# A change to a kernel

A Trainium2 kernel in Tile for eight cores. Each change is traced through the code before it is run; then its result is given, and at the end why.

## The inputs

From the reference program:

~~~python
kernel_name = 'mk_prb_d1_jaxref_r2_31404b'
~~~

The reference program's inputs, by name, type and shape, before any split over the cores:

~~~text
L0_attn_x: bfloat16 [4, 1024, 1024]
L0_attn_Wq: bfloat16 [1024, 1024]
L0_attn_Wv: bfloat16 [1024, 1024]
L0_attn_Wg: bfloat16 [1024, 1024]
L0_attn_Wo: bfloat16 [1024, 1024]
L0_attn_beta: bfloat16 [16]
L0_attn_ln_g: bfloat16 [1024]
L0_attn_ln_b: bfloat16 [1024]
L0_ffn_router_w: bfloat16 [64, 1024]
L0_ffn_w1: bfloat16 [64, 384, 1024]
L0_ffn_v1: bfloat16 [64, 384, 1024]
L0_ffn_w2: bfloat16 [64, 384, 1024]
~~~

## The kernel

This version passes the check below.

~~~python
from concourse import mybir
import concourse.bass as bass
from concourse.libnrt import PhysicalAddress, get_dma_mask_from_physical, logical_to_physical_core_id
BF = mybir.dt.bfloat16
F32 = mybir.dt.float32
I32 = mybir.dt.int32
U32 = mybir.dt.uint32
ALU = mybir.AluOpType
ACT = mybir.ActivationFunctionType
AX = mybir.AxisListType
GROUP = [list(range(8))]
D = 1024
NT = 512
NE = 64
EL = 8
F = 384
KB = 1024
SA = 192
SB = 320
CUT = 2 * SA
EARLY = 4 * CUT
def input_shard_spec():
    e = (("core_a", "core_b", "hbm"), None, None)
    return {"L0_ffn_w1": e, "L0_ffn_v1": e, "L0_ffn_w2": e}
def send_to_rank0(tc, cc, sends):
    for arm in tc.SwitchCoreId([mybir.EngineType.Pool]):
        r = arm.logical % 8
        phys = [logical_to_physical_core_id(arm.logical - r + q, arm.node_id_4, trn_type="TRN2") for q in range(8)]
        masks = [get_dma_mask_from_physical(p, phys[0]) for p in phys]
        if r:
            pa = PhysicalAddress.from_phys(phys[0], node_id=arm.node_id_4)
            for sem, (_, parts) in zip(cc.sems, sends):
                for land, src in parts:
                    cc.remote_dma(land[:, r, :], src, remote_sem=sem, pid=pa.pnc, routing_id=pa.rid,
                                  dma_engine_mask=masks[r])
        else:
            cc.wait_entry_barrier(synchronizes=[land for land, _ in sends])
            total = sum(bin(m).count("1") for m in masks[1:])
            for sem, (land, parts) in zip(cc.sems, sends):
                cc.wait_inc(sem, total * len(parts), acquire=[land])
def kernel(tc, ins, outs):
    import contextlib
    nc = tc.nc
    out2d = outs[0].rearrange("b s d -> (b s) d")
    x2d = ins["L0_attn_x"].rearrange("b s d -> (b s) d")
    rw, w1, v1, w2 = (ins["L0_ffn_" + n] for n in ("router_w", "w1", "v1", "w2"))
    ET = mybir.EngineType
    dense = nc.dram_tensor("dense", [EARLY + 128, D], BF)
    sync_dep = mybir.DependencyInfo(mybir.DependencyClass.Sync, mybir.DependencyReason.DATA)
    def after(later, earlier):
        tc.add_manual_dep(later.ins, earlier.ins.name, sync_dep)
    loads = []
    def ld(dst, src, depth=2, transpose=False):
        i = (nc.sync.dma_start_transpose if transpose else nc.sync.dma_start)(dst, src)
        if depth and len(loads) >= depth:
            after(i, loads[-depth])
        loads.append(i)
        return i
    with contextlib.ExitStack() as st:
        big = st.enter_context(tc.sbuf_pool(name="big", bufs=1))
        cst = st.enter_context(tc.sbuf_pool(name="cst", bufs=1))
        tmp = st.enter_context(tc.sbuf_pool(name="tmp", bufs=2))
        psA = st.enter_context(tc.psum_pool(name="psA", bufs=4))
        psH = st.enter_context(tc.psum_pool(name="psH", bufs=2))
        st.enter_context(tc.manual_schedule(engines={ET.PE, ET.SP, ET.Pool, ET.DVE, ET.Activation}))
        def at(kb, shape, dt, name):
            return big.tile(shape, dt, name=name, offset=int(kb * KB))
        def ct(shape, dt, name):
            return cst.tile(shape, dt, name=name)
        def psa():
            return psA.tile([128, 512], F32, name="ps", tag="a")
        pid = nc.sync.partition_id()
        rowa = nc.sync.snap((pid // 2) * 1024 + (pid % 2) * SA)
        rowb = nc.sync.snap((pid // 2) * 1024 + CUT + (pid % 2) * SB)
        xtok = [at(104 + 2 * k, [128, D], BF, f"xtok{k}") for k in range(4)]
        ld(xtok[0][:], x2d[bass.ds(rowa, 128), :], depth=0)
        ld(xtok[1][0:64, :], x2d[bass.ds(rowa + 128, 64), :], depth=0)
        ld(xtok[1][64:128, :], x2d[bass.ds(rowb, 64), :], depth=0)
        ld(xtok[2][:], x2d[bass.ds(rowb + 64, 128), :], depth=0)
        ld(xtok[3][:], x2d[bass.ds(rowb + 192, 128), :], depth=0)
        rws = at(44, [64, D], BF, "rws")
        ld(rws[:], rw[:, :], depth=0)
        def load_w(n, kb, depth):
            t = at(kb, [128, 8, D], BF, "w" + n)
            i = [ld(t[:, 4 * hf:4 * hf + 4, :],
                    ins["L0_attn_W" + n][hf * 512:(hf + 1) * 512, :].rearrange("(c p) n -> p c n", p=128), depth)
                 for hf in range(2)]
            return t, i
        beta = ct([128, 8], BF, "beta")
        b2 = ins["L0_attn_beta"].rearrange("(c two) -> two c", two=2)
        for hh in range(2):
            ld(beta[hh * 64:(hh + 1) * 64, :], b2[hh:hh + 1, :].to_broadcast([64, 8]), depth=0)
        Wv, _ = load_w("v", 72, 0)
        Wg, _ = load_w("g", 88, 3)
        lngb = ct([128, 2, 8], BF, "lngb")
        for i, n in enumerate(("ln_g", "ln_b")):
            ld(lngb[:, i, :], ins["L0_attn_" + n].rearrange("(c p) -> p c", p=128), depth=3)
        zt = at(46, [128, 1024], BF, "zt")
        nc.vector.memset(zt[:], 0.0)
        ones = ct([128, 128], BF, "ones")
        nc.vector.memset(ones[:], 1.0)
        nhalf = ct([128, 1], F32, "nhalf")
        nc.vector.memset(nhalf[:], -0.5)
        mskb = ct([128, 2, NE], BF, "mskb")
        nc.vector.memset(mskb[:], 0.0)
        zflat = dense[:, :].rearrange("r d -> (r d)")
        zsize = [262144] * 6 + [131072]
        zoff = [sum(zsize[:i]) for i in range(len(zsize))]
        def zero(z, eng):
            n = zsize[z]
            return eng(zflat[zoff[z]:zoff[z] + n].rearrange("(p a f) -> p a f", p=128, f=1024),
                       zt[:].unsqueeze(1).to_broadcast([128, n // 131072, 1024]))
        warm = ct([128, 1], F32, "warm")
        nc.scalar.activation(warm[:], nhalf[:], ACT.Exp)
        pidg = nc.gpsimd.partition_id()
        ident = ct([128, 128], BF, "ident")
        nc.gpsimd.affine_select(out=ident[:], in_=ones[:], pattern=[[1, 128]], compare_op=ALU.is_equal, fill=0.0,
                                base=0, channel_multiplier=-1)
        tri = ct([128, 128], BF, "tri")
        nc.gpsimd.affine_select(out=tri[:], in_=ones[:], pattern=[[1, 128]], compare_op=ALU.is_gt, fill=0.0,
                                base=0, channel_multiplier=-1)
        iq = ct([128, 256], F32, "iq")
        nc.gpsimd.iota(iq[:], pattern=[[1, 256]], base=0, channel_multiplier=0, allow_small_or_imprecise_dtypes=True)
        ip = ct([128, 1], F32, "ip")
        nc.gpsimd.iota(ip[:], pattern=[[0, 1]], base=0, channel_multiplier=1, allow_small_or_imprecise_dtypes=True)
        RH = ct([128, EL, 68], BF, "RH")
        nc.gpsimd.tensor_copy(RH[:, :, 65], ip[:].to_broadcast([128, EL]))
        nc.gpsimd.memset(RH[:, :, 66:67], 1.0)
        rst = at(172, [128, EL, 32], F32, "rst")
        nc.gpsimd.memset(rst[:], 1.0)
        nc.gpsimd.memset(rst[:, :, 0:1], 0.0)
        ipi = ct([128, 1], I32, "ipi")
        nc.vector.tensor_copy(ipi[:], ip[:])
        plo = ct([128, 1], I32, "plo")
        nc.vector.tensor_single_scalar(plo[:], ipi[:], 7, op=ALU.bitwise_and)
        plf = ct([128, 1], F32, "plf")
        nc.vector.tensor_copy(plf[:], plo[:])
        jm = ct([128, 8], F32, "jm")
        nc.vector.tensor_scalar(jm[:], iq[:, :8], plf[:], None, op0=ALU.is_equal)
        phi = ct([128, 1], F32, "phi")
        nc.vector.tensor_tensor(phi[:], ip[:], plf[:], op=ALU.subtract)
        nc.vector.tensor_scalar(phi[:], phi[:], 0.125, 120.0, op0=ALU.mult, op1=ALU.add)
        selw = ct([128, 256], BF, "selw")
        nc.vector.tensor_scalar(selw[:], iq[:], phi[:], None, op0=ALU.is_equal)
        top = ct([128, 1], F32, "top")
        nc.vector.tensor_single_scalar(top[:], ip[:], 64.0, op=ALU.is_ge)
        sel1 = []
        for h in range(2):
            a, b = SA // 8 * h + 16, CUT // 8 + SB // 8 * h - 8
            nc.vector.tensor_single_scalar(phi[:], phi[:], float(a - (120 if h == 0 else SA // 8 * (h - 1) + 16)), op=ALU.add)
            ph_ = ct([128, 1], F32, f"ph{h}")
            nc.vector.scalar_tensor_tensor(ph_[:], top[:], float(b - a), phi[:], op0=ALU.mult, op1=ALU.add)
            sel1.append(ct([128, 128], BF, f"sel1{h}"))
            nc.vector.tensor_scalar(sel1[h][:], iq[:, :128], ph_[:], None, op0=ALU.is_equal)
        nc.vector.tensor_single_scalar(RH[:, :, 67], ip[:].to_broadcast([128, EL]), float(CUT // 8), op=ALU.is_ge)
        mv = ct([128, 4, 2], F32, "mv")
        rstd = ct([128, 4], F32, "rstd")
        xn = at(112, [128, 4, D], BF, "xn")
        xT = at(36, [128, 8, NT], BF, "xT")
        xnT = at(128, [128, 8, NT], BF, "xnT")
        rwT = ct([128, 8, NE], BF, "rwT")
        def transpose8(dst, src, copy, pool=None, tag="a"):
            pt = (pool or psA).tile([128, 8, 128], BF, name="pt" + tag, tag=tag)
            for c in range(8):
                nc.tensor.transpose(pt[:, c, :], src[:, c * 128:(c + 1) * 128], ident[:])
            copy(dst, pt[:])
        def raw_t(k):
            transpose8(xT[:, :, k * 128:(k + 1) * 128], xtok[k], nc.scalar.copy, psH, "hv"[k % 2])
        def norm_t(k, copy):
            transpose8(xnT[:, :, k * 128:(k + 1) * 128], xn[:, k, :], copy)
        def stats(k):
            stt = tmp.tile([128, 2, 6], F32, name="stt")
            for hf in range(2):
                nc.vector.bn_stats(stt[:, hf, :], xtok[k][:, hf * 512:(hf + 1) * 512])
            nc.vector.bn_aggr(mv[:, k, :], stt[:].rearrange("p a b -> p (a b)"))
            ve = tmp.tile([128, 1], F32, name="ve")
            nc.vector.tensor_scalar_add(ve[:], mv[:, k, 1:2], 1e-5)
            nc.gpsimd.tensor_tensor(rstd[:, k:k + 1], ve[:], nhalf[:, 0:1], op=ALU.pow)
        def normalise(k):
            nc.vector.tensor_scalar(xn[:, k, :], xtok[k][:], mv[:, k, 0:1], rstd[:, k:k + 1],
                                    op0=ALU.subtract, op1=ALU.mult)
        lam = ct([128, 8], F32, "lam")
        raw_t(0)
        stats(0)
        raw_t(1)
        stats(1)
        normalise(0)
        norm_t(0, nc.scalar.copy)
        raw_t(2)
        stats(2)
        normalise(1)
        norm_t(1, nc.scalar.copy)
        nc.scalar.activation(lam[:], beta[:], ACT.Exp, scale=-1.0)
        raw_t(3)
        stats(3)
        normalise(2)
        norm_t(2, nc.scalar.copy)
        normalise(3)
        norm_t(3, nc.vector.tensor_copy)
        pt = psA.tile([128, 8, 128], BF, name="pt", tag="a")
        for c in range(8):
            nc.tensor.transpose(pt[:, c, :NE], rws[:, c * 128:(c + 1) * 128], ident[:64, :64])
        nc.scalar.copy(rwT[:], pt[:, :, :NE])
        nc.vector.tensor_scalar_add(lam[:], lam[:], 1.0)
        nc.vector.reciprocal(lam[:], lam[:])
        lp32 = at(0, [128, 8, 256], F32, "lp32")
        nc.gpsimd.tensor_copy(lp32[:, :, 0], lam[:])
        w = 1
        while w < 256:
            nc.gpsimd.tensor_tensor(lp32[:, :, w:2 * w], lp32[:, :, 0:w],
                                    lp32[:, :, w - 1:w].to_broadcast([128, 8, w]), op=ALU.mult)
            w *= 2
        lampow = at(136, [128, 8, SB], BF, "lampow")
        lend = ct([128, 2, 8], F32, "lend")
        nc.gpsimd.tensor_copy(lend[:, 0, :], lp32[:, :, SA - 1])
        nc.gpsimd.tensor_tensor(lend[:, 1, :], lp32[:, :, 255], lp32[:, :, 63], op=ALU.mult)
        nc.gpsimd.tensor_tensor(lampow[:, :, 256:SB], lp32[:, :, 0:64],
                                lp32[:, :, 255:256].to_broadcast([128, 8, 64]), op=ALU.mult)
        y = at(141, [128, 8, NT], BF, "y")
        segs = ((0, SA), (SA, NT))
        vps = {}
        def v_mm(c, d0, d1):
            if c not in vps:
                vps[c] = psa()
            for d in range(d0, d1):
                nc.tensor.matmul(vps[c][:], lhsT=Wv[:, d, c * 128:(c + 1) * 128], rhs=xnT[:, d, :],
                                 start=d == 0, stop=d == 7)
        def scan(c):
            for a, z in segs:
                nc.vector.tensor_tensor_scan(y[:, c, a:z], lam[:, c:c + 1].to_broadcast([128, z - a]),
                                             vps[c][:, a:z], 0.0, op0=ALU.mult, op1=ALU.add)
        psr = psH.tile([128, 4, NE], F32, name="psr", tag="h")
        pss_ = psH.tile([128, 512], F32, name="pss_", tag="v")
        for c in range(2):
            v_mm(c, 0, 4)
        for c in range(8):
            nc.tensor.matmul(pss_[:, :NE], lhsT=ones[:], rhs=rwT[:, c, :], start=c == 0, stop=c == 7)
        srw = ct([128, NE], F32, "srw")
        nc.vector.tensor_copy(srw[:], pss_[:, :NE])
        for k in range(4):
            for c in range(8):
                nc.tensor.matmul(psr[:, k, :], lhsT=xT[:, c, k * 128:(k + 1) * 128], rhs=rwT[:, c, :],
                                 start=c == 0, stop=c == 7)
        for c in range(2):
            v_mm(c, 4, 8)
        for c in range(2, 4):
            v_mm(c, 0, 8)
        nm = ct([128, 4], F32, "nm")
        nc.vector.tensor_single_scalar(nm[:], mv[:, :, 0], -1.0, op=ALU.mult)
        lg = at(8, [128, 4, NE], F32, "lg")
        m8 = ct([128, 4, 8], F32, "m8")
        rep = at(9, [128, 4, NE], F32, "rep")
        msk = at(10, [128, 4, NE], F32, "msk")
        ex = at(11, [128, 4, NE], F32, "ex")
        bi = ct([128, 4], F32, "bi")
        sm = ct([128, 4], F32, "sm")
        for k in range(4):
            nc.vector.scalar_tensor_tensor(lg[:, k, :], srw[:], nm[:, k:k + 1], psr[:, k, :], op0=ALU.mult, op1=ALU.add)
        for k in range(4):
            nc.vector.max(m8[:, k, :], lg[:, k, :])
        nc.vector.scalar_tensor_tensor(bi[:], m8[:, :, 0], -1.0, rstd[:], op0=ALU.mult, op1=ALU.mult)
        for k in range(4):
            nc.scalar.activation(ex[:, k, :], lg[:, k, :], ACT.Exp, bias=bi[:, k:k + 1], scale=rstd[:, k:k + 1])
        for k in range(4):
            nc.vector.match_replace(rep[:, k, :], m8[:, k, :], lg[:, k, :], -3.0e38)
        nc.vector.tensor_tensor(msk[:], rep[:], lg[:], op=ALU.not_equal)
        nc.vector.tensor_tensor(ex[:], ex[:], msk[:], op=ALU.mult)
        nc.vector.tensor_reduce(sm[:], ex[:], axis=AX.X, op=ALU.add)
        nc.vector.reciprocal(sm[:], sm[:])
        for k in range(4):
            nc.vector.tensor_scalar(ex[:, k, :], ex[:, k, :], sm[:, k:k + 1], 1e-30, op0=ALU.mult, op1=ALU.max)
        Gs = ct([128, 8, 4, EL], BF, "Gs")
        nc.vector.tensor_tensor(Gs[:].rearrange("p s k e -> p k s e"), ex[:].rearrange("p k (s e) -> p k s e", s=8),
                                msk[:].rearrange("p k (s e) -> p k s e", s=8), op=ALU.mult)
        Gr = ct([128, 8, 4 * EL], BF, "Gr")
        with tc.collective(replica_groups=GROUP, shared_outs=[Gr[:]], sems=1) as cc:
            n = cc.remote_dma_broadcast_einops(Gr[:], Gs[:].rearrange("p s k e -> p s (k e)"), remote_sem=cc.sems[0],
                                               rearrange="R p S f -> S p R f")
            sent = cc.last_trigger
            cc.wait_inc(cc.sems[0], n, acquire=[Gr[:]])
        nc.scalar.copy(mskb[:, 0, :], msk[:, 0, :])
        nc.scalar.copy(mskb[0:64, 1, :], msk[0:64, 1, :])
        Wq, wq_i = load_w("q", 54, 2)
        after(wq_i[0], sent)
        ew = {}
        def load_e(e, transposes=True, rest=True):
            o = (e % 4) * 18
            if rest:
                ew[e, 2] = at(o + 12, [128, 3, D], BF, f"w2s{e}")
                ld(ew[e, 2][:], w2[e].rearrange("(a p) d -> p a d", p=128))
            if transposes:
                for i, (kb, src) in enumerate(((o, w1), (o + 6, v1))):
                    ew[e, i] = at(kb, [128, 8, F], BF, f"w{i}T{e}")
                    ld(ew[e, i][:], src[e], transpose=True)
        for z in range(7):
            zero(z, ld)
        load_e(0, transposes=False)
        load_e(1, transposes=False)
        gate = at(149, [128, 8, NT], BF, "gate")
        def gates(c):
            ps = psa()
            for d in range(8):
                nc.tensor.matmul(ps[:], lhsT=Wg[:, d, c * 128:(c + 1) * 128], rhs=xnT[:, d, :],
                                 start=d == 0, stop=d == 7)
            nc.scalar.activation(gate[:, c, :], ps[:], ACT.Silu)
        for c in range(8):
            scan(c)
            if c < 4:
                v_mm(c + 4, 0, 8)
        rg = at(48, [128, 8, 8, 32], BF, "rg")
        Grv = Gr[:].rearrange("p (b h) (k e) -> p k h b e", h=2, k=4)
        for j in range(8):
            o = [rg[:, h * 4:h * 4 + 4, j, :].rearrange("p k (b e) -> p k b e", b=4) for h in range(2)]
            for h in range(2):
                nc.scalar.activation(o[h], Grv[:, :, h, :, :], ACT.Copy, scale=jm[:, j:j + 1])
        nc.scalar.copy(lampow[:, :, 0:256], lp32[:])
        psG = psH.tile([128, 512], F32, name="psG", tag="h")
        for i, (h, k) in enumerate((h, k) for h in range(2) for k in range(4)):
            o = 120 - (SA // 8 * h if k == 0 else CUT // 8 + SB // 8 * h + 16 * k - 24)
            nc.tensor.matmul(psG[:, :256], lhsT=sel1[h][:] if k == 1 else selw[:, o:o + 128],
                             rhs=rg[:, h * 4 + k, :, :].rearrange("p j f -> p (j f)"), start=i == 0, stop=i == 7)
        ends = ct([128, 80], F32, "ends")
        nc.vector.tensor_copy(ends[:, 0:8], y[:, :, SA - 1])
        nc.vector.tensor_copy(ends[:, 8:16], y[:, :, NT - 1])
        ps = psa()
        for k in range(2):
            nc.tensor.matmul(ps[:, :NE], lhsT=ones[:], rhs=mskb[:, k, :], start=k == 0, stop=k == 1)
        nc.vector.tensor_copy(ends[:, 16:80], ps[:, :NE])
        eall = ct([128, 8, 80], F32, "eall")
        with tc.collective(replica_groups=GROUP, shared_outs=[eall[:]], sems=1) as cc:
            n = cc.remote_dma_broadcast_einops(eall[:], ends[:], remote_sem=cc.sems[0], repeat="R p f -> S p R f")
            cc.wait_inc(cc.sems[0], n, acquire=[eall[:]])
        Gt = at(52, [128, 32, EL], F32, "Gt")
        nc.vector.tensor_copy(Gt[:].rearrange("p j e -> p (j e)"), psG[:, :256])
        Ge = Gt[:].rearrange("p j e -> p e j")
        mk = at(53, [128, EL, 32], F32, "mk")
        nc.vector.tensor_single_scalar(mk[:], Ge, 0.0, op=ALU.is_gt)
        nc.scalar.copy(RH[:, :, 32:64], Ge)
        rel = at(171, [128, EL, 32], F32, "rel")
        nc.vector.tensor_tensor_scan(rel[:].rearrange("p e j -> p (e j)"), rst[:].rearrange("p e j -> p (e j)"),
                                     mk[:].rearrange("p e j -> p (e j)"), 0.0, op0=ALU.mult, op1=ALU.add)
        tot = ct([128, EL], BF, "tot")
        nc.vector.tensor_copy(tot[:], rel[:, :, 31])
        nc.scalar.copy(RH[:, :, 0:32], rel[:])
        ps = psa()
        nc.tensor.matmul(ps[:, :EL], lhsT=tri[:], rhs=tot[:], start=True, stop=True)
        gates(0)
        cpr = ct([128, EL], F32, "cpr")
        nc.vector.tensor_copy(cpr[:], ps[:, :EL])
        cin = ct([128, EL], F32, "cin")
        nc.vector.tensor_tensor(cin[:], cpr[:], tot[:], op=ALU.add)
        nc.vector.tensor_single_scalar(RH[:, :, 64], cpr[:], 200.0, op=ALU.min)
        ohb = at(8, [128, EL, 128], BF, "ohb")
        def onehot(e):
            oh = tmp.tile([128, 128], F32, name="oh")
            nc.vector.tensor_scalar(oh[:], iq[:, :128], cpr[:, e:e + 1], None, op0=ALU.is_ge)
            nc.vector.scalar_tensor_tensor(ohb[:, e, :], iq[:, :128], cin[:, e:e + 1], oh[:], op0=ALU.is_lt,
                                           op1=ALU.mult)
        slots = ct([128, EL, 68], F32, "slots")
        gates(1)
        for e in range(EL):
            onehot(e)
        gates(2)
        for hf in range(2):
            ps = psa()
            for e4 in range(4):
                e = hf * 4 + e4
                nc.tensor.matmul(ps[:, e4 * 68:(e4 + 1) * 68], lhsT=ohb[:, e, :], rhs=RH[:, e, :], start=True, stop=True)
            nc.vector.tensor_copy(slots[:, hf * 4:hf * 4 + 4, :].rearrange("p e f -> p (e f)"), ps[:, :272])
        qr = ct([128, EL], F32, "qr")
        nc.vector.tensor_tensor(qr[:], ip[:].to_broadcast([128, EL]), slots[:, :, 64], op=ALU.subtract)
        le = at(169, [128, EL, 32], F32, "le")
        nc.vector.tensor_tensor(le[:], slots[:, :, 0:32], qr[:].unsqueeze(2).to_broadcast([128, EL, 32]), op=ALU.is_le)
        cnt = ct([128, EL], F32, "cnt")
        nc.vector.tensor_reduce(cnt[:], le[:], axis=AX.X, op=ALU.add)
        ci = ct([128, EL], I32, "ci")
        nc.vector.tensor_copy(ci[:], cnt[:])
        cb = ct([128, EL], I32, "cb")
        nc.vector.tensor_single_scalar(cb[:], ci[:], 3, op=ALU.bitwise_and)
        bfl = ct([128, EL], F32, "bfl")
        nc.vector.tensor_copy(bfl[:], cb[:])
        xr = ct([128, EL], F32, "xr")
        nc.vector.tensor_tensor(xr[:], cnt[:], bfl[:], op=ALU.subtract)
        nc.vector.tensor_single_scalar(xr[:], xr[:], 0.25, op=ALU.mult)
        nc.vector.scalar_tensor_tensor(xr[:], slots[:, :, 65], 8.0, xr[:], op0=ALU.mult, op1=ALU.add)
        nc.vector.scalar_tensor_tensor(xr[:], bfl[:], 1024.0, xr[:], op0=ALU.mult, op1=ALU.add)
        xi = ct([128, EL], U32, "xi")
        nc.vector.tensor_copy(xi[:], xr[:])
        xgr, xgT = {}, {}
        def gather(e):
            xgr[e] = at(112 + 2 * e, [128, D], BF, f"xg{e}")
            nc.gpsimd.indirect_dma_start(out=xgr[e][:], out_offset=None, in_=x2d,
                                         in_offset=bass.IndirectOffsetOnAxis(ap=xi[:, e:e + 1], axis=0))
        rs_ = {}
        def token_stats(e):
            xg = xgr[e]
            st6 = tmp.tile([128, 2, 6], F32, name="st6")
            for hf in range(2):
                nc.vector.bn_stats(st6[:, hf, :], xg[:, hf * 512:(hf + 1) * 512])
            mv2 = tmp.tile([128, 2], F32, name="mv2")
            nc.vector.bn_aggr(mv2[:], st6[:].rearrange("p a b -> p (a b)"))
            ve = tmp.tile([128, 1], F32, name="ve")
            nc.vector.tensor_scalar_add(ve[:], mv2[:, 1:2], 1e-5)
            rs = tmp.tile([128, 1], F32, name="rs")
            nc.gpsimd.tensor_tensor(rs[:], ve[:], nhalf[:, 0:1], op=ALU.pow)
            rs_[e] = (mv2, rs)
        def token_norm(e):
            xg, (mv2, rs) = xgr[e], rs_[e]
            nb = tmp.tile([128, 1], F32, name="nb")
            nc.vector.scalar_tensor_tensor(nb[:], mv2[:, 0:1], -1.0, rs[:], op0=ALU.mult, op1=ALU.mult)
            nc.scalar.activation(xg[:], xg[:], ACT.Identity, bias=nb[:], scale=rs[:])
        def token_t(e):
            xgT[e] = at(157 + 2 * e, [128, 8, 128], BF, f"xgT{e}")
            transpose8(xgT[e][:], xgr[e], nc.scalar.copy)
        bsel = ct([128, 2, 16], F32, "bsel")
        par = nc.gpsimd.snap((pidg // 2) * 2)
        nc.gpsimd.tensor_copy(bsel[:], eall[:, bass.ds(par, 2), 0:16])
        hf_ = ct([128, 1], F32, "hf_")
        nc.gpsimd.tensor_copy(hf_[:], iq[:, bass.ds(pidg % 2, 1)])
        for e in range(EL):
            gather(e)
        S = [bsel[:, 0, 0:8]]
        for g, (cc_, o) in enumerate(((1, 0), (0, 8))):
            t = ct([128, 8], F32, f"S{g}")
            nc.vector.tensor_tensor(t[:], lend[:, g, :], S[-1], op=ALU.mult)
            nc.vector.tensor_tensor(t[:], t[:], bsel[:, cc_, o:o + 8], op=ALU.add)
            S.append(t[:])
        cry = ct([128, 2, 8], F32, "cry")
        nc.vector.tensor_scalar(cry[:, 0, :], S[0], hf_[:], None, op0=ALU.mult)
        dS = ct([128, 8], F32, "dS")
        nc.vector.tensor_tensor(dS[:], S[2], S[1], op=ALU.subtract)
        nc.vector.scalar_tensor_tensor(cry[:, 1, :], dS[:], hf_[:], S[1], op0=ALU.mult, op1=ALU.add)
        def carry(c):
            for g, (a, z) in enumerate(segs):
                nc.vector.scalar_tensor_tensor(y[:, c, a:z], lampow[:, c, 0:z - a], cry[:, g, c:c + 1], y[:, c, a:z],
                                               op0=ALU.mult, op1=ALU.add)
        for c in range(3, 8):
            gates(c)
        for c in range(8):
            carry(c)
        ye, hT = {}, {}
        def hidden(e):
            ph = psH.tile([128, 512], F32, name="ph", tag="h")
            pv = psH.tile([128, 512], F32, name="pv", tag="v")
            for i, pt in enumerate((ph, pv)):
                for a in range(3):
                    for d in range(8):
                        nc.tensor.matmul(pt[:, a * 128:(a + 1) * 128], lhsT=ew[e, i][:, d, a * 128:(a + 1) * 128],
                                         rhs=xgT[e][:, d, :], start=d == 0, stop=d == 7)
            sl = tmp.tile([128, F], BF, name="sl")
            nc.scalar.activation(sl[:], ph[:, :F], ACT.Silu)
            hT[e] = tmp.tile([128, F], BF, name="hT")
            nc.vector.tensor_tensor(hT[e][:], pv[:, :F], sl[:], op=ALU.mult)
        load_e(0, rest=False)
        load_e(1, rest=False)
        load_e(2)
        Wo, _ = load_w("o", 72, 2)
        pss = psH.tile([128, 512], F32, name="pss", tag="h")
        psq = psH.tile([128, 512], F32, name="psq", tag="v")
        y2s = {}
        acc = [at(173 + 2 * i, [128, NT], F32, f"acc{i}") for i in range(2)]
        accb = [at(177 + i, [128, NT], BF, f"accb{i}") for i in range(2)]
        def sums(c):
            for i, (t, p) in enumerate(((y[:, c, :], pss), (y2s[c][:], psq))):
                if c in (1, 2, 3, 4, 5):
                    nc.gpsimd.tensor_tensor(acc[i][:], (y[:, 0, :], y2s[0][:])[i] if c == 1 else acc[i][:], t, op=ALU.add)
                if c == 5:
                    nc.gpsimd.tensor_copy(accb[i][:], acc[i][:])
                if c > 5:
                    nc.tensor.matmul(p[:], lhsT=ones[:], rhs=t, start=c == 6, stop=False)
                if c == 7:
                    nc.tensor.matmul(p[:], lhsT=ones[:], rhs=accb[i][:], start=False, stop=True)
        for c in range(8):
            ps = psa()
            for d in range(8):
                nc.tensor.matmul(ps[:], lhsT=Wq[:, d, c * 128:(c + 1) * 128], rhs=xnT[:, d, :],
                                 start=d == 0, stop=d == 7)
            nc.vector.tensor_tensor(y[:, c, :], ps[:], y[:, c, :], op=ALU.mult)
            y2s[c] = tmp.tile([128, NT], BF, name="y2", tag="t3", bufs=3)
            nc.scalar.activation(y2s[c][:], y[:, c, :], ACT.Square)
            token_stats(c)
            if c >= 1:
                token_norm(c - 1)
                sums(c - 1)
            if c >= 2:
                token_t(c - 2)
            if c == 3:
                le2 = at(170, [128, EL, 32], F32, "le2")
                qr1 = ct([128, EL], F32, "qr1")
                nc.vector.tensor_scalar_add(qr1[:], qr[:], 1.0)
                nc.vector.tensor_tensor(le2[:], slots[:, :, 0:32], qr1[:].unsqueeze(2).to_broadcast([128, EL, 32]),
                                        op=ALU.is_equal)
                nc.vector.tensor_tensor(le2[:], le2[:], slots[:, :, 32:64], op=ALU.mult)
                wsl = ct([128, EL], F32, "wsl")
                nc.vector.tensor_reduce(wsl[:], le2[:], axis=AX.X, op=ALU.add)
                nc.vector.tensor_tensor(wsl[:], wsl[:], slots[:, :, 66], op=ALU.mult)
                late = ct([128, EL], F32, "late")
                nc.vector.tensor_tensor(late[:], slots[:, :, 66], slots[:, :, 67], op=ALU.mult)
                early = ct([128, EL], F32, "early")
                nc.vector.tensor_tensor(early[:], slots[:, :, 66], late[:], op=ALU.subtract)
                def dest(valid, width, base, spare, name):
                    sp = ct([128, 1], F32, name + "s")
                    nc.vector.tensor_scalar_add(sp[:], ip[:], float(spare))
                    dr = ct([128, EL], F32, name + "f")
                    nc.vector.scalar_tensor_tensor(dr[:], bfl[:], float(width - 1024), xr[:], op0=ALU.mult, op1=ALU.add)
                    nc.vector.tensor_scalar(dr[:], dr[:], sp[:], float(base), op0=ALU.subtract, op1=ALU.subtract)
                    nc.vector.tensor_tensor(dr[:], dr[:], valid[:], op=ALU.mult)
                    nc.vector.tensor_scalar(dr[:], dr[:], sp[:], None, op0=ALU.add)
                    di = ct([128, EL], U32, name)
                    nc.vector.tensor_copy(di[:], dr[:])
                    return di
                di = dest(early, CUT, 0, EARLY, "di")
        token_norm(7)
        token_t(6)
        sums(7)
        token_t(7)
        lng = ct([128, 2, 8], F32, "lng")
        nc.vector.tensor_copy(lng[:], lngb[:])
        mean = at(120, [128, NT], F32, "mean")
        nc.vector.tensor_single_scalar(mean[:], pss[:], 1.0 / D, op=ALU.mult)
        meanb = at(126, [128, NT], BF, "meanb")
        nc.scalar.copy(meanb[:], mean[:])
        m2 = at(124, [128, NT], F32, "m2")
        nc.vector.tensor_tensor(m2[:], mean[:], mean[:], op=ALU.mult)
        R = at(122, [128, NT], F32, "R")
        nc.vector.scalar_tensor_tensor(R[:], psq[:], 1.0 / D, m2[:], op0=ALU.mult, op1=ALU.subtract)
        nc.vector.tensor_scalar(R[:], R[:], 0.0, 1e-5, op0=ALU.max, op1=ALU.add)
        nc.scalar.activation(R[:], R[:], ACT.Sqrt)
        hidden(0)
        nc.vector.reciprocal(R[:], R[:])
        def apply_ln(c0):
            t3 = {}
            for c in (c0, c0 + 1):
                t1 = at(124 + c % 2, [128, NT], BF, f"t1{c}")
                nc.vector.tensor_tensor(t1[:], y[:, c, :], meanb[:], op=ALU.subtract)
                nc.vector.tensor_tensor(t1[:], t1[:], R[:], op=ALU.mult)
                t3[c] = tmp.tile([128, NT], BF, name="t3", tag="t3", bufs=3)
                nc.scalar.activation(t3[c][:], t1[:], ACT.Identity, bias=lng[:, 1, c:c + 1], scale=lng[:, 0, c:c + 1])
            for c in (c0, c0 + 1):
                nc.vector.tensor_tensor(y[:, c, :], t3[c][:], gate[:, c, :], op=ALU.mult)
        def output(e):
            ye[e] = at(157 + 2 * e, [128, D], BF, f"ye{e}")
            for n in range(2):
                ps = psa()
                for a in range(3):
                    nc.tensor.matmul(ps[:], lhsT=hT[e][:, a * 128:(a + 1) * 128],
                                     rhs=ew[e, 2][:, a, n * 512:(n + 1) * 512], start=a == 0, stop=a == 2)
                nc.scalar.activation(ye[e][:, n * 512:(n + 1) * 512], ps[:], ACT.Copy, scale=wsl[:, e:e + 1])
            nc.gpsimd.indirect_dma_start(out=dense[:, :],
                                         out_offset=bass.IndirectOffsetOnAxis(ap=di[:, e:e + 1], axis=0),
                                         in_=ye[e][:], in_offset=None, compute_op=ALU.add)
        ot = at(112, [128, 4, D], BF, "ot")
        def project(k, n, stop=True):
            ps = psa()
            for d in range(8):
                nc.tensor.matmul(ps[:], lhsT=y[:, d, k * 128:(k + 1) * 128], rhs=Wo[:, d, n * 512:(n + 1) * 512],
                                 start=d == 0, stop=stop and d == 7)
            return ps
        def add_to(k, n, ps, other, rows=128):
            nc.vector.tensor_tensor(ot[:rows, k, n * 512:(n + 1) * 512], ps[:rows, :],
                                    other[:rows, n * 512:(n + 1) * 512], op=ALU.add)
        def load_t(e):
            o = (e % 4) * 18
            for i, (kb, src) in enumerate(((o, w1), (o + 6, v1))):
                ew[e, i] = at(kb, [128, 8, F], BF, f"w{i}T{e}")
                ld(ew[e, i][:], src[e], transpose=True)
        def load_2(e):
            ew[e, 2] = at((e % 4) * 18 + 12, [128, 3, D], BF, f"w2s{e}")
            ld(ew[e, 2][:], w2[e].rearrange("(a p) d -> p a d", p=128))
        def project_to(k):
            for n in range(2):
                add_to(k, n, project(k, n), xtok[k])
        load_t(3)
        load_2(3)
        for e in range(1, EL):
            hidden(e)
            if e < 7:
                output(e - 1)
            if e + 3 < EL:
                load_t(e + 3)
                if e + 3 == 5:
                    load_2(5)
                elif e + 3 == 4:
                    load_2(4)
                elif e + 3 == 7:
                    load_2(6)
                    load_2(7)
            if e <= 2:
                apply_ln(4 * e - 4)
                apply_ln(4 * e - 2)
            if e in (3, 4):
                project_to(e - 1)
        la2 = at(88, [128, 8, D], BF, "la2")
        la3 = at(120, [128, 8, D], BF, "la3")
        la1 = at(149, [128, 8, 512], BF, "la1")
        issued0 = ct([128, 2], BF, "issued0")
        for i in range(2):
            nc.gpsimd.tensor_copy(issued0[:, i:i + 1], ew[7, i][:, 0, 0:1])
        with tc.collective(replica_groups=GROUP, shared_outs=[la2[:], la3[:]], sems=2, stream="to0",
                           alternate_barrier_sems=True) as cc:
            send_to_rank0(tc, cc, [(la2[:], [(la2, ot[:, 2, :])]), (la3[:], [(la3, ot[:, 3, :])])])
        output(6)
        output(7)
        mo0 = at(0, [128, 8, D], BF, "mo0")
        mo1 = at(18, [64, 8, D], BF, "mo1")
        with tc.collective(replica_groups=GROUP, shared_outs=[mo0[:], mo1[:]], sems=2) as cc:
            dv = dense[0:EARLY, :].rearrange("(s r) d -> s r d", s=8)
            for i, (m, a, z) in enumerate(((mo0, 0, 128), (mo1, 128, 192))):
                n = cc.remote_dma_broadcast_einops(m[:], dv[:, a:z, :], remote_sem=cc.sems[i],
                                                   rearrange="R S p d -> S p R d")
                cc.wait_inc(cc.sems[i], n, acquire=[m[:]])
        project_to(1)
        with tc.collective(replica_groups=GROUP, shared_outs=[la1[:]], sems=1, stream="to0",
                           alternate_barrier_sems=True) as cc:
            send_to_rank0(tc, cc, [
                (la1[:], [(la1[64 * n:64 * n + 64], ot[64:128, 1, 512 * n:512 * n + 512]) for n in range(2)])])
        def write_out(row, rows, src):
            return nc.sync.dma_start(out2d[row:row + rows, :], src, cond=(pid == 0))
        def write_half(row, p0, la):
            w_ = [write_out(row(0), 64, ot[p0:p0 + 64, 1, :])]
            for h in range(2):
                b0 = 1 - h
                r = row(2 * b0 + h)
                for n in range(2):
                    dst = out2d.rearrange("(b s) (n f) -> n s b f", b=4, n=2)[n, r - 1024 * b0:r - 1024 * b0 + 64, b0:, :]
                    w_.append(nc.sync.dma_start(dst, la[64 * n:64 * n + 64, 2 * b0 + h::2, :], cond=(pid == 0)))
            return w_
        ra = lambda c: (c // 2) * 1024 + (c % 2) * SA
        rb = lambda c: (c // 2) * 1024 + CUT + (c % 2) * SB
        ws = []
        for k, la in ((2, la2), (3, la3)):
            ws += [write_out(rb(c) + 64 + 128 * (k - 2), 128, la[:, c, :] if c else ot[:, k, :]) for c in range(8)]
        ws += write_half(rb, 64, la1)
        p0s = [project(0, n, stop=False) for n in range(2)]
        for n in range(2):
            for r in range(8):
                nc.tensor.matmul(p0s[n][:], lhsT=ident[:], rhs=mo0[:, r, n * 512:(n + 1) * 512], start=False, stop=r == 7)
            add_to(0, n, p0s[n], xtok[0])
        for n in range(2):
            ps = psa()
            for r in range(8):
                nc.tensor.matmul(ps[0:64, :], lhsT=ident[0:64, 0:64], rhs=mo1[:, r, n * 512:(n + 1) * 512],
                                 start=r == 0, stop=r == 7)
            add_to(1, n, ps, ot[:, 1, :], rows=64)
        lb0 = at(36, [128, 8, D], BF, "lb0")
        lb1 = at(52, [128, 8, 512], BF, "lb1")
        with tc.collective(replica_groups=GROUP, shared_outs=[lb0[:], lb1[:]], sems=2, stream="to0",
                           alternate_barrier_sems=True) as cc:
            send_to_rank0(tc, cc, [
                (lb0[:], [(lb0, ot[:, 0, :])]),
                (lb1[:], [(lb1[64 * n:64 * n + 64], ot[0:64, 1, 512 * n:512 * n + 512]) for n in range(2)])])
        for c in range(8):
            write_out(ra(c), 128, lb0[:, c, :] if c else ot[:, 0, :])
        write_half(lambda c: ra(c) + 128, 0, lb1)
~~~

## The check

Each version is built for the chip and then run in the instruction-level simulator with its race detector on. The run must end, and the outputs must be finite and agree with the reference within bounds. A version can fail by a data race, a semaphore race, a deadlock, NaN or inf, wrong values, a read of memory that it has not written, or a refusal by the build. The simulator fills memory that was never written with NaN and refuses most reads of bytes that still belong to an earlier tile. Tile gives a tile its slot at its first write; tiles of one tag take their slots in the order in which the code first writes them, while other ready work may be reordered; a deadlock over slots is found when the kernel is built.

## Change 1, to the kernel above

~~~diff
--- before.py
+++ after.py
@@ -22,21 +22,21 @@
 def input_shard_spec():
     e = (("core_a", "core_b", "hbm"), None, None)
     return {"L0_ffn_w1": e, "L0_ffn_v1": e, "L0_ffn_w2": e}
-def send_to_rank0(tc, cc, sends):
+def send_to_rank0(tc, cc, sends, sems):
     for arm in tc.SwitchCoreId([mybir.EngineType.Pool]):
         r = arm.logical % 8
         phys = [logical_to_physical_core_id(arm.logical - r + q, arm.node_id_4, trn_type="TRN2") for q in range(8)]
         masks = [get_dma_mask_from_physical(p, phys[0]) for p in phys]
         if r:
             pa = PhysicalAddress.from_phys(phys[0], node_id=arm.node_id_4)
-            for sem, (_, parts) in zip(cc.sems, sends):
+            for sem, (_, parts) in zip(sems, sends):
                 for land, src in parts:
                     cc.remote_dma(land[:, r, :], src, remote_sem=sem, pid=pa.pnc, routing_id=pa.rid,
                                   dma_engine_mask=masks[r])
         else:
             cc.wait_entry_barrier(synchronizes=[land for land, _ in sends])
             total = sum(bin(m).count("1") for m in masks[1:])
-            for sem, (land, parts) in zip(cc.sems, sends):
+            for sem, (land, parts) in zip(sems, sends):
                 cc.wait_inc(sem, total * len(parts), acquire=[land])
 def kernel(tc, ins, outs):
     import contextlib
@@ -104,7 +104,7 @@
         mskb = ct([128, 2, NE], BF, "mskb")
         nc.vector.memset(mskb[:], 0.0)
         zflat = dense[:, :].rearrange("r d -> (r d)")
-        zsize = [262144] * 6 + [131072]
+        zsize = [131072] * 13
         zoff = [sum(zsize[:i]) for i in range(len(zsize))]
         def zero(z, eng):
             n = zsize[z]
@@ -280,8 +280,6 @@
             cc.wait_inc(cc.sems[0], n, acquire=[Gr[:]])
         nc.scalar.copy(mskb[:, 0, :], msk[:, 0, :])
         nc.scalar.copy(mskb[0:64, 1, :], msk[0:64, 1, :])
-        Wq, wq_i = load_w("q", 54, 2)
-        after(wq_i[0], sent)
         ew = {}
         def load_e(e, transposes=True, rest=True):
             o = (e % 4) * 18
@@ -292,8 +290,11 @@
                 for i, (kb, src) in enumerate(((o, w1), (o + 6, v1))):
                     ew[e, i] = at(kb, [128, 8, F], BF, f"w{i}T{e}")
                     ld(ew[e, i][:], src[e], transpose=True)
-        for z in range(7):
-            zero(z, ld)
+        for z in range(8):
+            zero(z, lambda d, s_: ld(d, s_, 4))
+        Wq, _ = load_w("q", 54, 3)
+        for z in range(8, 13):
+            zero(z, lambda d, s_: ld(d, s_, 4))
         load_e(0, transposes=False)
         load_e(1, transposes=False)
         gate = at(149, [128, 8, NT], BF, "gate")
@@ -342,9 +343,9 @@
         tot = ct([128, EL], BF, "tot")
         nc.vector.tensor_copy(tot[:], rel[:, :, 31])
         nc.scalar.copy(RH[:, :, 0:32], rel[:])
+        gates(0)
         ps = psa()
         nc.tensor.matmul(ps[:, :EL], lhsT=tri[:], rhs=tot[:], start=True, stop=True)
-        gates(0)
         cpr = ct([128, EL], F32, "cpr")
         nc.vector.tensor_copy(cpr[:], ps[:, :EL])
         cin = ct([128, EL], F32, "cin")
@@ -361,6 +362,7 @@
         for e in range(EL):
             onehot(e)
         gates(2)
+        gates(3)
         for hf in range(2):
             ps = psa()
             for e4 in range(4):
@@ -397,11 +399,11 @@
             st6 = tmp.tile([128, 2, 6], F32, name="st6")
             for hf in range(2):
                 nc.vector.bn_stats(st6[:, hf, :], xg[:, hf * 512:(hf + 1) * 512])
-            mv2 = tmp.tile([128, 2], F32, name="mv2")
+            mv2 = tmp.tile([128, 2], F32, name="mv2", bufs=4)
             nc.vector.bn_aggr(mv2[:], st6[:].rearrange("p a b -> p (a b)"))
             ve = tmp.tile([128, 1], F32, name="ve")
             nc.vector.tensor_scalar_add(ve[:], mv2[:, 1:2], 1e-5)
-            rs = tmp.tile([128, 1], F32, name="rs")
+            rs = tmp.tile([128, 1], F32, name="rs", bufs=4)
             nc.gpsimd.tensor_tensor(rs[:], ve[:], nhalf[:, 0:1], op=ALU.pow)
             rs_[e] = (mv2, rs)
         def token_norm(e):
@@ -434,7 +436,7 @@
             for g, (a, z) in enumerate(segs):
                 nc.vector.scalar_tensor_tensor(y[:, c, a:z], lampow[:, c, 0:z - a], cry[:, g, c:c + 1], y[:, c, a:z],
                                                op0=ALU.mult, op1=ALU.add)
-        for c in range(3, 8):
+        for c in range(4, 8):
             gates(c)
         for c in range(8):
             carry(c)
@@ -479,11 +481,12 @@
             y2s[c] = tmp.tile([128, NT], BF, name="y2", tag="t3", bufs=3)
             nc.scalar.activation(y2s[c][:], y[:, c, :], ACT.Square)
             token_stats(c)
+            if c >= 2:
+                token_norm(c - 2)
             if c >= 1:
-                token_norm(c - 1)
                 sums(c - 1)
-            if c >= 2:
-                token_t(c - 2)
+            if 4 <= c:
+                token_t(c - 4)
             if c == 3:
                 le2 = at(170, [128, EL, 32], F32, "le2")
                 qr1 = ct([128, EL], F32, "qr1")
@@ -510,28 +513,27 @@
                     nc.vector.tensor_copy(di[:], dr[:])
                     return di
                 di = dest(early, CUT, 0, EARLY, "di")
-        token_norm(7)
-        token_t(6)
         sums(7)
-        token_t(7)
         lng = ct([128, 2, 8], F32, "lng")
         nc.vector.tensor_copy(lng[:], lngb[:])
-        mean = at(120, [128, NT], F32, "mean")
+        mean = at(173, [128, NT], F32, "mean")
         nc.vector.tensor_single_scalar(mean[:], pss[:], 1.0 / D, op=ALU.mult)
-        meanb = at(126, [128, NT], BF, "meanb")
+        meanb = at(138, [128, NT], BF, "meanb")
         nc.scalar.copy(meanb[:], mean[:])
-        m2 = at(124, [128, NT], F32, "m2")
+        m2 = at(175, [128, NT], F32, "m2")
         nc.vector.tensor_tensor(m2[:], mean[:], mean[:], op=ALU.mult)
-        R = at(122, [128, NT], F32, "R")
+        R = at(136, [128, NT], F32, "R")
         nc.vector.scalar_tensor_tensor(R[:], psq[:], 1.0 / D, m2[:], op0=ALU.mult, op1=ALU.subtract)
         nc.vector.tensor_scalar(R[:], R[:], 0.0, 1e-5, op0=ALU.max, op1=ALU.add)
         nc.scalar.activation(R[:], R[:], ACT.Sqrt)
         hidden(0)
+        token_norm(6)
         nc.vector.reciprocal(R[:], R[:])
+        token_norm(7)
         def apply_ln(c0):
             t3 = {}
             for c in (c0, c0 + 1):
-                t1 = at(124 + c % 2, [128, NT], BF, f"t1{c}")
+                t1 = at(139 + c % 2, [128, NT], BF, f"t1{c}")
                 nc.vector.tensor_tensor(t1[:], y[:, c, :], meanb[:], op=ALU.subtract)
                 nc.vector.tensor_tensor(t1[:], t1[:], R[:], op=ALU.mult)
                 t3[c] = tmp.tile([128, NT], BF, name="t3", tag="t3", bufs=3)
@@ -574,81 +576,75 @@
         load_2(3)
         for e in range(1, EL):
             hidden(e)
-            if e < 7:
-                output(e - 1)
+            if e <= 4:
+                token_t(e + 3)
+            if e == 6:
+                la2 = at(88, [128, 8, D], BF, "la2")
+                la3 = at(120, [128, 8, D], BF, "la3")
+                la1 = at(149, [128, 8, 512], BF, "la1")
+                issued0 = ct([128, 2], BF, "issued0")
+                for i in range(2):
+                    nc.gpsimd.tensor_copy(issued0[:, i:i + 1], ew[7, i][:, 0, 0:1])
+                with tc.collective(replica_groups=GROUP, shared_outs=[la2[:], la3[:]], sems=2, stream="to0",
+                                   alternate_barrier_sems=True) as cc:
+                    send_to_rank0(tc, cc, [(la2[:], [(la2, ot[:, 2, :])]), (la3[:], [(la3, ot[:, 3, :])])],
+                                  cc.sems)
+            output(e - 1)
             if e + 3 < EL:
                 load_t(e + 3)
-                if e + 3 == 5:
-                    load_2(5)
-                elif e + 3 == 4:
-                    load_2(4)
-                elif e + 3 == 7:
-                    load_2(6)
-                    load_2(7)
+                for i in {4: (4,), 5: (5,), 7: (6, 7)}.get(e + 3, ()):
+                    load_2(i)
             if e <= 2:
                 apply_ln(4 * e - 4)
                 apply_ln(4 * e - 2)
             if e in (3, 4):
                 project_to(e - 1)
-        la2 = at(88, [128, 8, D], BF, "la2")
-        la3 = at(120, [128, 8, D], BF, "la3")
-        la1 = at(149, [128, 8, 512], BF, "la1")
-        issued0 = ct([128, 2], BF, "issued0")
-        for i in range(2):
-            nc.gpsimd.tensor_copy(issued0[:, i:i + 1], ew[7, i][:, 0, 0:1])
-        with tc.collective(replica_groups=GROUP, shared_outs=[la2[:], la3[:]], sems=2, stream="to0",
+        output(7)
+        HD = D // 2
+        mo = [at(0, [128, 8, HD], BF, "mo0"), at(8, [128, 8, HD], BF, "mo1"), at(18, [64, 8, D], BF, "mo2")]
+        with tc.collective(replica_groups=GROUP, shared_outs=[m[:] for m in mo], sems=3) as cc:
+            dv = dense[0:EARLY, :].rearrange("(s r) d -> s r d", s=8)
+            for i, (a, z, c0, c1) in enumerate(((0, 128, 0, HD), (0, 128, HD, D), (128, SA, 0, D))):
+                n = cc.remote_dma_broadcast_einops(mo[i][:], dv[:, a:z, c0:c1], remote_sem=cc.sems[i],
+                                                   rearrange="R S p d -> S p R d")
+                cc.wait_inc(cc.sems[i], n, acquire=[mo[i][:]])
+        writes = []
+        def write(dst, src):
+            i = nc.sync.dma_start(dst, src, cond=(pid == 0))
+            if len(writes) >= 2:
+                after(i, writes[-2])
+            writes.append(i)
+        def write_ranks(row0, rows, la, own, c0=0, c1=D):
+            write(out2d[row0:row0 + rows, c0:c1], own)
+            o4 = outs[0].rearrange("b s d -> s b d")
+            step = SA if row0 < CUT else SB
+            write(o4[row0:row0 + rows, 1:, c0:c1], la[:, 2::2, :])
+            write(o4[row0 + step:row0 + step + rows, :, c0:c1], la[:, 1::2, :])
+        write_ranks(CUT + 64, 128, la2, ot[:, 2, :])
+        write_ranks(CUT + 192, 128, la3, ot[:, 3, :])
+        project_to(1)
+        lb = [at(36, [128, 8, HD], BF, "lb0"), at(44, [128, 8, HD], BF, "lb1"), at(52, [128, 8, HD], BF, "lb2")]
+        with tc.collective(replica_groups=GROUP, shared_outs=[la1[:]] + [l[:] for l in lb], sems=4, stream="to0",
                            alternate_barrier_sems=True) as cc:
-            send_to_rank0(tc, cc, [(la2[:], [(la2, ot[:, 2, :])]), (la3[:], [(la3, ot[:, 3, :])])])
-        output(6)
-        output(7)
-        mo0 = at(0, [128, 8, D], BF, "mo0")
-        mo1 = at(18, [64, 8, D], BF, "mo1")
-        with tc.collective(replica_groups=GROUP, shared_outs=[mo0[:], mo1[:]], sems=2) as cc:
-            dv = dense[0:EARLY, :].rearrange("(s r) d -> s r d", s=8)
-            for i, (m, a, z) in enumerate(((mo0, 0, 128), (mo1, 128, 192))):
-                n = cc.remote_dma_broadcast_einops(m[:], dv[:, a:z, :], remote_sem=cc.sems[i],
-                                                   rearrange="R S p d -> S p R d")
-                cc.wait_inc(cc.sems[i], n, acquire=[m[:]])
-        project_to(1)
-        with tc.collective(replica_groups=GROUP, shared_outs=[la1[:]], sems=1, stream="to0",
-                           alternate_barrier_sems=True) as cc:
-            send_to_rank0(tc, cc, [
-                (la1[:], [(la1[64 * n:64 * n + 64], ot[64:128, 1, 512 * n:512 * n + 512]) for n in range(2)])])
-        def write_out(row, rows, src):
-            return nc.sync.dma_start(out2d[row:row + rows, :], src, cond=(pid == 0))
-        def write_half(row, p0, la):
-            w_ = [write_out(row(0), 64, ot[p0:p0 + 64, 1, :])]
-            for h in range(2):
-                b0 = 1 - h
-                r = row(2 * b0 + h)
-                for n in range(2):
-                    dst = out2d.rearrange("(b s) (n f) -> n s b f", b=4, n=2)[n, r - 1024 * b0:r - 1024 * b0 + 64, b0:, :]
-                    w_.append(nc.sync.dma_start(dst, la[64 * n:64 * n + 64, 2 * b0 + h::2, :], cond=(pid == 0)))
-            return w_
-        ra = lambda c: (c // 2) * 1024 + (c % 2) * SA
-        rb = lambda c: (c // 2) * 1024 + CUT + (c % 2) * SB
-        ws = []
-        for k, la in ((2, la2), (3, la3)):
-            ws += [write_out(rb(c) + 64 + 128 * (k - 2), 128, la[:, c, :] if c else ot[:, k, :]) for c in range(8)]
-        ws += write_half(rb, 64, la1)
-        p0s = [project(0, n, stop=False) for n in range(2)]
+            def halves(la, p0):
+                return [(la[64 * n:64 * n + 64], ot[p0:p0 + 64, 1, HD * n:HD * n + HD]) for n in range(2)]
+            send_to_rank0(tc, cc, [(la1[:], halves(la1, 64))], cc.sems[0:1])
+            p0s = [project(0, n, stop=False) for n in range(2)]
+            for n in range(2):
+                for r in range(8):
+                    nc.tensor.matmul(p0s[n][:], lhsT=ident[:], rhs=mo[n][:, r, :], start=False, stop=r == 7)
+                add_to(0, n, p0s[n], xtok[0])
+                send_to_rank0(tc, cc, [(lb[n][:], [(lb[n], ot[:, 0, HD * n:HD * n + HD])])], cc.sems[1 + n:2 + n])
+            for n in range(2):
+                ps = psa()
+                for r in range(8):
+                    nc.tensor.matmul(ps[0:64, :], lhsT=ident[0:64, 0:64], rhs=mo[2][:, r, n * 512:(n + 1) * 512],
+                                     start=r == 0, stop=r == 7)
+                add_to(1, n, ps, ot[:, 1, :], rows=64)
+            send_to_rank0(tc, cc, [(lb[2][:], halves(lb[2], 0))], cc.sems[3:4])
         for n in range(2):
-            for r in range(8):
-                nc.tensor.matmul(p0s[n][:], lhsT=ident[:], rhs=mo0[:, r, n * 512:(n + 1) * 512], start=False, stop=r == 7)
-            add_to(0, n, p0s[n], xtok[0])
+            write_ranks(CUT, 64, la1[64 * n:64 * n + 64], ot[64:128, 1, n * HD:n * HD + HD], n * HD, n * HD + HD)
         for n in range(2):
-            ps = psa()
-            for r in range(8):
-                nc.tensor.matmul(ps[0:64, :], lhsT=ident[0:64, 0:64], rhs=mo1[:, r, n * 512:(n + 1) * 512],
-                                 start=r == 0, stop=r == 7)
-            add_to(1, n, ps, ot[:, 1, :], rows=64)
-        lb0 = at(36, [128, 8, D], BF, "lb0")
-        lb1 = at(52, [128, 8, 512], BF, "lb1")
-        with tc.collective(replica_groups=GROUP, shared_outs=[lb0[:], lb1[:]], sems=2, stream="to0",
-                           alternate_barrier_sems=True) as cc:
-            send_to_rank0(tc, cc, [
-                (lb0[:], [(lb0, ot[:, 0, :])]),
-                (lb1[:], [(lb1[64 * n:64 * n + 64], ot[0:64, 1, 512 * n:512 * n + 512]) for n in range(2)])])
-        for c in range(8):
-            write_out(ra(c), 128, lb0[:, c, :] if c else ot[:, 0, :])
-        write_half(lambda c: ra(c) + 128, 0, lb1)
+            write_ranks(0, 128, lb[n], ot[:, 0, n * HD:n * HD + HD], n * HD, n * HD + HD)
+        for n in range(2):
+            write_ranks(128, 64, lb[2][64 * n:64 * n + 64], ot[0:64, 1, n * HD:n * HD + HD], n * HD, n * HD + HD)
~~~

### Trace

1. Hunks in order.
- `send_to_rank0` takes a list of semaphores.
- `zsize` becomes 13 pieces; the zero DMAs use depth 4, and Wq loads between them without `after(wq_i[0], sent)`.
- `gates(0)` moves above the `tri` matmul; `gates(3)` moves above the slots loop.
- `mv2` and `rs` get `bufs=4`.
- `token_norm` lags by 2 and `token_t` by 4; norms 6 and 7 follow `hidden(0)`, and transposes 4..7 run in the expert loop.
- `mean`, `meanb`, `m2`, `R` and `t1` move to 173, 138, 175, 136 and 139/140 KiB.
- The la2/la3 collective moves to e == 6; `output(e-1)` runs for every e.
- `mo` becomes three tiles, `lb` three tiles; la1 and lb share one collective with four semaphores and four `send_to_rank0` calls.
- Output writes become `write_ranks`, chained two deep.

2. Zeroing. `dense` has 4*384+128 = 1664 rows, 1664*1024 = 1,703,936 elements; 13*131072 = 1,703,936. Each piece is `[128, 1, 1024]` against `zt` broadcast by n // 131072 = 1. Loops 0..7 and 8..12 cover all 13. `loads[-4]` exists by then. The whole of `dense` is zeroed.

3. Wq without its dependency. Wq covers 54..70. Around it are rg 48..52, Gt 52..53, mk 53..54 and Wv 72..88. The removed edge only placed it after the first broadcast's trigger; no bytes it writes belong to that broadcast. `wq_i` has no other reader.

4. Gates. `gates(0..3)` then `range(4, 8)` gives each c once. Does the tri matmul still get its own bank? `gates` takes a local `ps`, and the outer `ps = psa()` now comes after it, so `cpr` reads the tri result. psA has four slots, and every user is evacuated by ACT or DVE before four more are taken.

5. Stats rotation. At c = 0 stats(0); at c = 2 stats(2), then norm(0); at c = 7 stats(7), norm(5). So 5, 6 and 7 are at most live with 4 slots; norms 6 and 7 follow. With two slots three would not fit, so `bufs=4` matters on both `mv2` and `rs`. `ve` dies within its own call, and `nb` does not outlive its norm. Growth is 128 bytes per partition.

6. Transposes against norms. c = 4 gives `token_t(0)`, whose norm came at c = 2; c = 7 gives `token_t(3)`, normed at c = 5. Then e = 1 gives `token_t(4)` (norm 4 at c = 6), e = 3 gives 6 and e = 4 gives 7, after norms 6 and 7. `hidden(e)` reads `xgT[e]`: `hidden(4)` needs the one from e = 1, `hidden(7)` the one from e = 4. Each is present, none missing.

7. Does the late life of xg collide? xg4..7 hold 120..128. The old `mean`, `R`, `m2` and `meanb` sat exactly there, and all moved. New places: R 136..138, meanb 138..139, t1 139 and 140..141, all inside lampow (136..141), whose last reader is `carry`, earlier. y begins at 141. `mean` 173..175 and `m2` 175..177 replace acc0 and acc1, whose last reader is the Pool copy into accb at c == 5. accb lies at 177..179, untouched. xgT6 (169..171) follows le and le2, and xgT7 (171..173) follows rel and rst; those readers are earlier.

8. `ot` at 112..120 replaces xg0..3, whose last reader `token_t(3)` is at c = 7; the first `ot` write is at e = 3. la3 at 120..136 replaces xg4..7 (last read e = 4) and xnT (last read in the Wq loop). la2 at 88..104 replaces Wg. All precede e == 6.

9. Expert loop slots. hT has two: `hidden(7)` takes the slot of hT[5], read by `output(5)` at e = 6; `output(6)` follows at e = 7. ye[e-1] reuses xgT[e-1] after `hidden(e-1)`. w2: `load_2(4)` at e = 1 follows `output(0)`; `load_2(5)` at e = 2 follows `output(1)`; `load_2(6)` and `load_2(7)` at e = 4 follow `output(2)` and `output(3)`. The dict yields exactly these.

10. Collective at e == 6. `ew[7, i]` was loaded at e = 4, so `issued0` makes Pool wait for the last transposes before this collective's sends. The Trainium skill's hang page warns of crossbar transposes in flight beside remote writes; SP issues transposes in order, but completion is not FIFO. `issued0` waits only on the two for expert 7. Those for 4..6 are read by hidden(4..6); `ld` chains each load to the one two before it, so earlier transposes have finished through that chain. `ot` rows 2 and 3 come from e = 3 and 4. Rank 0's Pool stalls until peers send, but their sends need nothing from rank 0 that comes behind that stall, so no cycle forms.

11. mo. mo0 0..8, mo1 8..16 replace expert 4's tiles (last read e = 5); mo2 18..34 replaces expert 5's. Column slices 0..512 and 512..1024 give `[128, 8, 512]`; rows 128..192 give 64 partitions. The broadcasts read `dense` after `output(7)`'s scatter. Three semaphores, each waited once.

12. The last collective. lb0 36..44, lb1 44..52, lb2 52..60 cover expert 6's and 7's tiles, read before `output(7)` ends. The sums: `p0s[n]` gets eight projection matmuls from `project(0, n, stop=False)`, then eight ident matmuls on `mo[n][:, r, :]`, 512 columns, stop at r = 7. Two p0s banks plus two more fit four. `add_to(1, ..., rows=64)` writes partitions 0..63 of ot row 1 while la1's sends read 64..127: disjoint.

13. Could repeated `cc.wait_entry_barrier` on rank 0 hang? It is now called four times in one collective, each naming its own landing tiles. If it consumed a count, call two would stall; if it is a threshold wait, it passes. The Trainium skill does not say, and the printed lines do not show its body. `wait_inc` totals use one semaphore per send, with `len(parts)` 2, 1, 1, 2, matching what the peers issue.

14. `write_ranks`. Ranks 2, 4, 6 go to batches 1..3 at row0, ranks 1, 3, 5, 7 to batches 0..3 at row0 + step; rank 0's own block goes to batch 0. row0 = 448 and 576 use 320; 384 uses 320; 0 and 128 use 192. Rows covered: even cores 0..192 and 384..704, odd 192..384 and 704..1024, both column halves. Index 0 of each landing tile, never written, is never read. Shapes agree, for example `[64, 3, 512]` on both sides.

15. Weighing: no fault was found. The riskiest new access is xg4..7 living past the LayerNorm statistics, closed by `R = at(136, ...)` and its neighbours. The remaining doubt is the repeated entry wait in step 13, a possible hang only. The forecast is a pass.

Verdict before the run: it passes the check (chance of passing: 73 in 100).

### Result

The version passed the check.

## Why change 1 passed

A near version deadlocked:

~~~text
concourse.bass_interp.DeadlockException: Deadlock detected!
Tile mv2_869 (needed by I-870, InstBNStatsAggregate from kernel.py::403) is waiting for a slot of tag 'mv2' (without tag= or offset=, a tile's tag is its name) of pool 'tmp' (bufs=2); all of that tag's slots are held by mv2_827, mv2_848.
Tile w0T3_1155 (needed by I-1156, InstDmaTransposeAnt from kernel.py::54) is waiting for a slot of tag 'offset=55296 bytes=6144 bufs=1 align_bytes=32' of pool 'big' (bufs=1); live tiles on the bytes of that tag's free slots: wq_468.
If the tiles on a line above must be live at the same time, raise bufs= for their tag or give some of them another tag.
[cut]
~~~

From that version to this one:

~~~diff
--- before.py
+++ after.py
@@ -400,9 +400,9 @@
             for hf in range(2):
                 nc.vector.bn_stats(st6[:, hf, :], xg[:, hf * 512:(hf + 1) * 512])
-            mv2 = tmp.tile([128, 2], F32, name="mv2")
+            mv2 = tmp.tile([128, 2], F32, name="mv2", bufs=4)
             nc.vector.bn_aggr(mv2[:], st6[:].rearrange("p a b -> p (a b)"))
             ve = tmp.tile([128, 1], F32, name="ve")
             nc.vector.tensor_scalar_add(ve[:], mv2[:, 1:2], 1e-5)
-            rs = tmp.tile([128, 1], F32, name="rs")
+            rs = tmp.tile([128, 1], F32, name="rs", bufs=4)
             nc.gpsimd.tensor_tensor(rs[:], ve[:], nhalf[:, 0:1], op=ALU.pow)
             rs_[e] = (mv2, rs)
~~~

The easiest place to break was the rotation of the token statistics. The change puts `token_norm(c - 2)` after `token_stats(c)`, so at c = 2 the norms of tokens 0 and 1 have not yet read their statistics when those of token 2 are written. Three pairs are live from then on, up to 5, 6 and 7 at c = 7. `mv2 = tmp.tile([128, 2], F32, name="mv2", bufs=4)` and the matching `rs` line give four slots.

The near version kept the pool's two. Its message says mv2_869, needed by the `bn_aggr`, waits for a slot while mv2_827 and mv2_848 hold both. These are likely tokens 2, 0 and 1. Under `manual_schedule`, which lists DVE, token 0's `nb` is a later DVE instruction in the code, so the slot it would free waits behind the blocked one. The rule comes from the message: a tag whose slots are all held blocks the next first write. The second line, w0T3_1155 waiting on wq_468, is likely a consequence: the Wq loop never reaches its end. The `rs` line has the same three-live count; whether `mv2` alone would suffice was not run.

In the base version the lag was one, so two slots held two live pairs.

The trace in hindsight. The forecast was right. Step 5 decided it: three live pairs, two slots too few, four enough; the near version's run confirms that for `mv2`. Its "matters on both" is not shown for `rs`: the `pow` that writes `rs` is on Pool, and the readers of token 0's `rs`, the DVE `nb` and the ACT `Identity`, are not queued behind it. Step 10 is false in "Rank 0's Pool stalls until peers send": `cc.wait_inc` without `block_collective=True` executes nothing and holds no engine; later accesses of la2 and la3 wait. Its finding of no cycle stands. Step 15 ranked the moved LayerNorm tiles as the riskiest access; the run shown broke at the slot count of step 5. Step 13 rested on the unprinted body of `cc.wait_entry_barrier`; the pass settles that four calls build and end in the simulator. Step 10's separation of transposes from remote writes is settled only for the checker, not for a chip.

To carry over. When a consumer is moved one loop trip later than its producer and the producer is written first in the trip, count the tiles live at that write for every tag passed between them, and compare with `bufs`.
